# A change to a kernel

A Trainium2 kernel in Tile for eight cores. Each change is traced through the code before it is run; then its result is given, and at the end why.

## The inputs

From the reference program:

~~~python
kernel_name = 'mk_xattn_ffn_d1_seqx_r4_7411a9'
~~~

The reference program's inputs, by name, type and shape, before any split over the cores:

~~~text
x: bfloat16 [2, 512, 256]
ctx_1024: bfloat16 [2, 1024, 256]
L0_xattn_cos: bfloat16 [1024, 32]
L0_xattn_sin: bfloat16 [1024, 32]
L0_xattn_ln_lat_g: bfloat16 [256]
L0_xattn_ln_lat_b: bfloat16 [256]
L0_xattn_ln_ctx_g: bfloat16 [256]
L0_xattn_ln_ctx_b: bfloat16 [256]
L0_xattn_Wq: bfloat16 [256, 1024]
L0_xattn_Wkv: bfloat16 [256, 2048]
L0_xattn_Wo: bfloat16 [1024, 256]
L0_xattn_bo: bfloat16 [256]
L0_ffn_wg: bfloat16 [256, 8]
L0_ffn_W: bfloat16 [8, 256, 256]
L0_ffn_b: bfloat16 [8, 256]
~~~

## The kernel

This version passes the check below.

~~~python
import numpy as np
import concourse.bass as bass
from concourse import mybir
from concourse.masks import make_identity
BF = mybir.dt.bfloat16
F32 = mybir.dt.float32
U32 = mybir.dt.uint32
AF = mybir.ActivationFunctionType
OP = mybir.AluOpType
ET = mybir.EngineType
HD = 64
D = 256
EPS = 1e-5
SHIFT = -60.0
E_HI = float(np.exp(np.float64(11.0 + SHIFT)))
E_LO = float(np.exp(np.float64(-11.0 + SHIFT)))
SCALE = 0.125
NE = 8
CAP = 128.0
GROUPS = [list(range(8))]
ALL = ("core_a", "core_b", "hbm")
def input_shard_spec():
    return {
        "x": ("core_a", ("core_b", "hbm"), None),
        "ctx_1024": ("core_a", ("core_b", "hbm"), None),
        "L0_xattn_Wq": (None, ALL),
    }
def kernel(tc, ins, outs):
    nc = tc.nc
    v, s, g, t, sy = nc.vector, nc.scalar, nc.gpsimd, nc.tensor, nc.sync
    out = outs[0]
    Wkv = ins["L0_xattn_Wkv"]
    with tc.sbuf_pool(name="c", bufs=1) as cp, tc.sbuf_pool(name="w", bufs=2) as wp, \
            tc.psum_pool(name="ps", bufs=1) as pp:
        def big(name):
            return pp.tile([128, 1024], F32, name=name, tag="big", bufs=3)
        def bigb(name):
            return pp.tile([128, 2048], BF, name=name, tag="big", bufs=3)
        def one(name, dt=F32):
            return pp.tile([128, 512 if dt == F32 else 1024], dt, name=name, tag="one", bufs=2)
        x_sb = cp.tile([128, D], BF, name="x_sb")
        ctx_sb = cp.tile([128, 2, D], BF, name="ctx_sb")
        wk_sb = cp.tile([128, 2, 128], BF, name="wk_sb")
        wv_sb = cp.tile([128, 2, 128], BF, name="wv_sb")
        wq_sb = cp.tile([128, 2, 128], BF, name="wq_sb")
        cs_sb = cp.tile([128, 2, 4, 2, 32], BF, name="cs_sb")
        gbr = [cp.tile([4, 128], BF, name=f"gbr{i}") for i in range(2)]
        wo_sb = cp.tile([128, 8, D], BF, name="wo_sb")
        we_sb = [cp.tile([128, 4, 2, D], BF, name=f"we_sb{i}") for i in range(2)]
        weT = cp.tile([128, 2, NE * D], BF, name="weT")
        wg_sb = cp.tile([128, 2, NE], BF, name="wg_sb")
        bo_sb = cp.tile([1, D], BF, name="bo_sb")
        be_sb = cp.tile([1, NE * D], BF, name="be_sb")
        for i, nm in enumerate(("L0_xattn_ln_lat_g", "L0_xattn_ln_lat_b", "L0_xattn_ln_ctx_g", "L0_xattn_ln_ctx_b")):
            j = 2 * (i % 2)
            g.dma_start(out=gbr[i // 2][j:j + 2, :], in_=ins[nm][:].rearrange("(k p) -> k p", p=128))
        pid = sy.partition_id()
        s.dma_start(out=x_sb[:], in_=ins["x"][0, :, :])
        s.dma_start(out=ctx_sb[:], in_=ins["ctx_1024"][0, :, :].rearrange("(p t) d -> p t d", t=2))
        s.preload_act_table_set("natural_log_exp_and_others")
        for a, nm in enumerate(("L0_xattn_cos", "L0_xattn_sin")):
            s.dma_start(out=cs_sb[:, a], in_=ins[nm][:, :].rearrange("(g p t) c -> p g t c", g=4, t=2))
        wkv_v = Wkv[:, :].rearrange("(k p) c -> p k c", p=128)
        sy.dma_start(out=wk_sb[:], in_=wkv_v[:, :, bass.ds(pid * 128, 128)])
        sy.dma_start(out=wq_sb[:], in_=ins["L0_xattn_Wq"][:, :].rearrange("(k p) c -> p k c", p=128))
        sy.dma_start(out=wv_sb[:], in_=wkv_v[:, :, bass.ds(pid * 128 + 1024, 128)])
        we_v = ins["L0_ffn_W"][:, :, :].rearrange("e (q p) h -> p e q h", p=128)
        for e in range(4):
            sy.dma_start(out=we_sb[0][:, e], in_=we_v[:, e])
        sy.dma_start(out=wg_sb[:], in_=ins["L0_ffn_wg"][:, :].rearrange("(k p) e -> p k e", p=128))
        sy.dma_start(out=bo_sb[:], in_=ins["L0_xattn_bo"][:].rearrange("(o d) -> o d", o=1))
        sy.dma_start(out=be_sb[:], in_=ins["L0_ffn_b"][:, :].rearrange("(o e) d -> o (e d)", o=1))
        def late_loads():
            sy.dma_start(out=wo_sb[:], in_=ins["L0_xattn_Wo"][:, :].rearrange("(k p) d -> p k d", p=128))
            sy.dma_start(out=we_sb[1][:], in_=we_v[:, 4:8])
        ident = cp.tile([128, 128], BF, name="ident")
        ones_row = cp.tile([1, 128], BF, name="ones_row")
        eps_c = cp.tile([128, 2], F32, name="eps_c")
        va = [cp.tile([128, 8, 2, HD + 1], BF, name=f"va{b}") for b in range(2)]
        zw = cp.tile([128, 512], BF, name="zw")
        wsw = cp.tile([128, 2, 2, HD], BF, name="wsw")
        csx = cp.tile([128, 2, 2, 4, 4, 32], BF, name="csx")
        cT = [cp.tile([128, 2, 512], BF, name=f"cT{i}") for i in range(2)]
        iota_e = cp.tile([128, NE], F32, name="iota_e")
        Lm = cp.tile([128, 128], BF, name="Lm")
        pmt = cp.tile([128, 16, 128], BF, name="pmt")
        pm = cp.tile([128, 8, 128], BF, name="pm")
        st = cp.tile([128, 3, 6], F32, name="st")
        mv = cp.tile([128, 3, 2], F32, name="mv")
        lnv = cp.tile([128, 3], F32, name="lnv")
        rs = cp.tile([128, 3], F32, name="rs")
        xn = cp.tile([128, 1, D], BF, name="xn")
        ctxn = cp.tile([128, 2, D], BF, name="ctxn")
        xTl = cp.tile([128, 2, 2, 64], BF, name="xTl")
        cTl = [cp.tile([128, 2, 128], BF, name=f"cTl{i}") for i in range(2)]
        xall = [cp.tile([128, 8, 2, 64], BF, name=f"xall{i}") for i in range(2)]
        call = [cp.tile([128, 8, 2, 128], BF, name=f"call{i}") for i in range(2)]
        gbf = [cp.tile([128, 4], F32, name=f"gbf{i}") for i in range(2)]
        qT = [cp.tile([128, 2, 256], BF, name=f"qT{n}") for n in range(2)]
        kT = [[cp.tile([128, 512], BF, name=f"kT{b}{i}") for i in range(2)] for b in range(2)]
        on = [[cp.tile([128, 2, 2, HD], BF, name=f"on{b}{n}") for n in range(2)] for b in range(2)]
        ot = cp.tile([128, 8, 2, 64], BF, name="ot")
        rcv = cp.tile([128, 8, 2, 64], BF, name="rcv")
        oh_all = cp.tile([128, 8, NE], BF, name="oh_all")
        ohb = cp.tile([128, NE], BF, name="ohb")
        fin = cp.tile([128, D], BF, name="fin")
        fin_all = [cp.tile([32, 8, D], BF, name=f"fin_all{b}") for b in range(4)]
        def warm(ps, n):
            for _ in range(n):
                t.matmul(ps, zw[:, 0:128], zw[:], start=True, stop=True)
        def rstd(lo, hi, scale, col):
            s.activation(lnv[:, lo:hi], mv[:, lo:hi, 1], AF.Ln, scale=scale, bias=eps_c[:, col:col + 1])
            s.activation(rs[:, lo:hi], lnv[:, lo:hi], AF.Exp, scale=-0.5)
        def norm(dst, src, i):
            v.tensor_scalar(dst, src, mv[:, i, 0:1], rs[:, i:i + 1], op0=OP.subtract, op1=OP.mult)
        def aff(dst, src, gi, k):
            v.tensor_scalar(dst, src, gbf[gi][:, k:k + 1], gbf[gi][:, 2 + k:3 + k], op0=OP.mult, op1=OP.add)
        def load_gb(gi):
            gps = one("gps", BF)
            t.transpose(gps[:, 0:4], gbr[gi][:], ident[0:4, 0:4])
            v.tensor_copy(gbf[gi][:], gps[:, 0:4])
        def cs_build(eng, a, i):
            src = cs_sb[:, a, :, i].unsqueeze(2).to_broadcast([128, 4, 4, 32])
            if eng is s:
                s.copy(csx[:, i, a], src)
            else:
                eng.tensor_copy(csx[:, i, a], src)
        def cs_transp(i):
            cps = bigb("cps")
            for a in range(2):
                for j in range(4):
                    c = a * 512 + j * 128
                    t.transpose(cps[:, c:c + 128], csx[:, i, a, j].rearrange("p r c -> p (r c)"), ident[:])
            return cps
        def transp(tp, c0, src):
            for k in range(2):
                t.transpose(tp[:, c0 + k * 128:c0 + (k + 1) * 128], src[:, k * 128:(k + 1) * 128], ident[:])
        def we_transp(q, tp):
            for k in range(2):
                for e in range(2):
                    for fq in range(2):
                        c = k * 512 + e * 256 + fq * 128
                        ee = 2 * q + e
                        t.transpose(tp[:, c:c + 128], we_sb[ee // 4][:, ee % 4, fq, k * 128:(k + 1) * 128], ident[:])
        def we_evac(eng, q, tp):
            dst, src = weT[:, :, q * 512:(q + 1) * 512], tp[:, 0:1024].rearrange("p (k n) -> p k n", k=2)
            if eng is s:
                s.copy(dst, src)
            else:
                v.tensor_copy(dst, src)
        def kpair(name):
            kk = big(name)
            return [kk[:, 0:512], kk[:, 512:1024]]
        def mm_k(b, i, kk, g0=0, g1=4):
            n = (g1 - g0) * 128
            for w in range(2):
                for k in range(2):
                    lhs = wk_sb[:, k] if w == 0 else wsw[:, k].rearrange("p h c -> p (h c)")
                    t.matmul(kk[w][:, 0:n], lhs, call[i][:, b * 4 + g0:b * 4 + g1, k], start=k == 0, stop=k == 1)
        def ev_k(b, i, kk, eng, g0=0, g1=4):
            n = (g1 - g0) * 128
            sl = slice(g0 * 128, g1 * 128)
            t1 = wp.tile([128, 2, 512], BF, name="kt1", bufs=2)
            for w in range(2):
                v.tensor_tensor(t1[:, w, 0:n], kk[w][:, 0:n], cT[i][:, w, sl], op=OP.mult)
            eng.tensor_tensor(kT[b][i][:, sl], t1[:, 0, 0:n], t1[:, 1, 0:n], op=OP.add)
        def mm_q(n, qq):
            for b in range(2):
                for k in range(2):
                    t.matmul(qq[:, b * 256:(b + 1) * 256], wq_sb[:, k], xall[n][:, b * 4:(b + 1) * 4, k], start=k == 0, stop=k == 1)
        def ev_q(eng, n, qq):
            dst = qT[n][:].rearrange("p b n -> p (b n)")
            if eng is s:
                s.copy(dst, qq[:, 0:512])
            else:
                v.tensor_copy(dst, qq[:, 0:512])
        def mm_v(b, i, vv):
            for gg in range(4):
                for k in range(2):
                    t.matmul(vv[:, gg * 128:(gg + 1) * 128], call[i][:, b * 4 + gg, k], wv_sb[:, k], start=k == 0, stop=k == 1)
        def ev_v(eng, b, i, vv):
            dst = va[b][:, i * 4:(i + 1) * 4, :, 0:HD]
            src = vv[:, 0:512].rearrange("p (g h c) -> p g h c", g=4, h=2)
            if eng is s:
                s.copy(dst, src)
            else:
                v.tensor_copy(dst, src)
        P = {}
        O = {}
        cnt = {}
        def qk(b, n, i, gp):
            ps = big("sps")
            for u in range(2):
                gg = gp * 2 + u
                for h in range(2):
                    c = h * 512 + u * 256
                    t.matmul(ps[:, c:c + 256], kT[b][i][h * 64:(h + 1) * 64, gg * 128:(gg + 1) * 128],
                             qT[n][h * 64:(h + 1) * 64, b], start=True, stop=True)
            p_sb = wp.tile([128, 2, 2, 256], BF, name="p_sb", bufs=10)
            s.activation(p_sb[:].rearrange("p h i n -> p (h i n)"), ps[:], AF.Exp, scale=SCALE, bias=SHIFT)
            P[b, n, i, gp] = p_sb
        def cl(key):
            v.tensor_scalar(P[key][:], P[key][:], E_HI, E_LO, op0=OP.min, op1=OP.max)
        def av(b, n, i, gp):
            if (b, n) not in O:
                O[b, n] = pp.tile([128, 4, HD + 1], F32, name="ops", tag="one", bufs=2)
                cnt[b, n] = 0
            for h in range(2):
                for u in range(2):
                    for jj in range(2):
                        cnt[b, n] += 1
                        t.matmul(O[b, n][:, jj * 2 + h], P[b, n, i, gp][:, h, u, jj * 128:(jj + 1) * 128], va[b][:, i * 4 + gp * 2 + u, h],
                                 start=cnt[b, n] == 1, stop=cnt[b, n] == 32, skip_group_check=True)
        def fin_o(b, n):
            rz = wp.tile([128, 4, 1], F32, name="rz", bufs=2)
            v.reciprocal(rz[:], O[b, n][:, :, HD:HD + 1])
            v.tensor_tensor(on[b][n][:].rearrange("p j h d -> p (j h) d"), O[b, n][:, :, 0:HD], rz[:].to_broadcast([128, 4, HD]), op=OP.mult)
        def otr(b, n, tp):
            for jj in range(2):
                t.transpose(tp[:, b * 1024 + jj * 128:b * 1024 + (jj + 1) * 128], on[b][n][:, jj].rearrange("p h d -> p (h d)"), ident[:])
            v.tensor_copy(ot[:, b * 4:(b + 1) * 4, n], tp[:, b * 1024:b * 1024 + 256].rearrange("p (s f) -> p s f", f=64))
        with tc.manual_schedule(engines={ET.PE, ET.Activation, ET.DVE, ET.Pool}):
            make_identity(nc, ident[:])
            v.memset(zw[:], 0.0)
            v.memset(ones_row[:], 1.0)
            v.memset(eps_c[:, 0:1], EPS)
            v.memset(eps_c[:, 1:2], EPS * EPS)
            for b in range(2):
                v.memset(va[b][:, :, :, HD:HD + 1], 1.0)
            shared = [xall[0][:], xall[1][:], call[0][:], call[1][:], rcv[:], oh_all[:], fin_all[0][:], fin_all[1][:], fin_all[2][:], fin_all[3][:]]
            with tc.collective(replica_groups=GROUPS, shared_outs=shared, sems=10) as cc:
                def bcast(i, dst, src):
                    cc.remote_dma_broadcast_einops(dst[:], src, remote_sem=cc.sems[i], repeat="R p k n -> S p R k n")
                    cc.wait_inc(cc.sems[i], 16, acquire=[dst[:]])
                def a2a():
                    cc.remote_dma_broadcast_einops(rcv[:], ot[:], remote_sem=cc.sems[3], rearrange="R p S n f -> S p R n f")
                    cc.wait_inc(cc.sems[3], 16, acquire=[rcv[:]])
                wu = big("wu")
                warm(wu[:, 0:512], 8)
                cs_build(g, 0, 1)
                cs_build(g, 1, 1)
                v.bn_stats(st[:, 0], x_sb[:])
                v.bn_aggr(mv[:, 0], st[:, 0])
                rstd(0, 1, 1.0 + EPS, 1)
                v.bn_stats(st[:, 1], ctx_sb[:, 0])
                v.bn_stats(st[:, 2], ctx_sb[:, 1])
                norm(xn[:, 0], x_sb[:], 0)
                v.bn_aggr(mv[:, 1], st[:, 1])
                v.bn_aggr(mv[:, 2], st[:, 2])
                rstd(1, 3, 1.0, 0)
                cs_build(s, 0, 0)
                cs_build(s, 1, 0)
                load_gb(0)
                tpx = one("tpx", BF)
                transp(tpx, 0, xn[:, 0])
                for k in range(2):
                    aff(xTl[:, :, k], tpx[:, k * 128:(k + 1) * 128].rearrange("p (u n) -> p u n", u=2), 0, k)
                bcast(0, xall[0], xTl[:, 0])
                norm(ctxn[:, 0], ctx_sb[:, 0], 1)
                load_gb(1)
                norm(ctxn[:, 1], ctx_sb[:, 1], 2)
                warm(wu[:, 0:512], 1)
                for i in range(2):
                    tpc = one("tpc", BF)
                    transp(tpc, 0, ctxn[:, i])
                    for k in range(2):
                        aff(cTl[i][:, k], tpc[:, k * 128:(k + 1) * 128], 1, k)
                    bcast(1 + i, call[i], cTl[i][:])
                bcast(8, xall[1], xTl[:, 1])
                g.tensor_copy(wsw[:, :, :, 32:64], wk_sb[:].rearrange("p k (h c) -> p k h c", h=2)[:, :, :, 0:32])
                g.tensor_scalar(wsw[:, :, :, 0:32], wk_sb[:].rearrange("p k (h c) -> p k h c", h=2)[:, :, :, 32:64], -1.0, None, op0=OP.mult)
                for i in range(2):
                    cps = cs_transp(i)
                    s.copy(cT[i][:], cps[:, 0:1024].rearrange("p (a n) -> p a n", a=2))
                for q in range(2):
                    tp = one("wtp", BF)
                    we_transp(q, tp)
                    we_evac(v, q, tp)
                g.iota(iota_e[:], pattern=[[1, NE]], base=0, channel_multiplier=0, allow_small_or_imprecise_dtypes=True)
                g.memset(Lm[:], 1.0)
                g.affine_select(out=Lm[:], in_=Lm[:], compare_op=OP.is_ge, fill=0.0, base=-1,
                                pattern=[[1, 128]], channel_multiplier=-1)
                g.memset(pmt[:, 0:8], 1.0)
                g.memset(pmt[:, 8:16], 0.0)
                order = [(0, 0, 0, 0), (0, 0, 0, 1), (1, 0, 0, 0), (1, 0, 0, 1), (0, 0, 1, 0), (0, 0, 1, 1), (1, 0, 1, 0), (1, 0, 1, 1)]
                order += [(b, 1, i, gp) for b in range(2) for i in range(2) for gp in range(2)]
                L = len(order)
                qq = big("qq0")
                mm_q(0, qq)
                ev_q(s, 0, qq)
                ka = kpair("ka")
                mm_k(0, 0, ka, 0, 2)
                kb = kpair("kb")
                mm_k(0, 0, kb, 2, 4)
                kc = [one("kc0"), one("kc1")]
                mm_k(1, 0, kc)
                kcs = cp.tile([128, 2, 512], BF, name="kcs")
                for w in range(2):
                    s.copy(kcs[:, w], kc[w][:, 0:512])
                ev_k(0, 0, ka, v, 0, 2)
                qk(*order[0])
                ev_k(0, 0, kb, v, 2, 4)
                qk(*order[1])
                kd = kpair("kd")
                mm_k(0, 1, kd)
                v.tensor_tensor(kcs[:], kcs[:], cT[0][:], op=OP.mult)
                v.tensor_tensor(kT[1][0][:], kcs[:, 0], kcs[:, 1], op=OP.add)
                ke = [one("ke0"), one("ke1")]
                mm_k(1, 1, ke)
                ev_k(0, 1, kd, v)
                v.memset(wo_sb[0:1, 0, 0:1], 0.0)
                v.memset(we_sb[1][0:1, 0, 0, 0:1], 0.0)
                late_loads()
                ev_k(1, 1, ke, v)
                def f_v(b, i, eng, pool=big):
                    vv = pool("vv")
                    mm_v(b, i, vv)
                    ev_v(eng, b, i, vv)
                def f_q():
                    qq = big("qq1")
                    mm_q(1, qq)
                    ev_q(s, 1, qq)
                def f_we(q):
                    tp = one("wtp", BF)
                    we_transp(q, tp)
                    we_evac(s, q, tp)
                ys = []
                def f_y0():
                    ys.append(big(f"y{len(ys)}"))
                    for c in range(2):
                        e = (len(ys) - 1) * 2 + c
                        t.matmul(ys[-1][:, c * 512:(c + 1) * 512], ones_row[:], be_sb[:, e * 512:(e + 1) * 512], start=True, stop=False)
                otp = {}
                def f_otr(b, n):
                    otp[b, n] = bigb("otp")
                    otr(b, n, otp[b, n])
                mid = {0: [lambda: f_v(0, 0, s)], 1: [lambda: f_v(1, 0, s)], 2: [f_q],
                       3: [lambda: f_v(0, 1, v)], 4: [lambda: f_v(1, 1, v)],
                       10: [lambda: f_otr(0, 0)], 12: [lambda: f_otr(1, 0)], 14: [f_y0]}
                post = {8: [lambda: fin_o(0, 0)], 9: [lambda: fin_o(1, 0)], 14: [lambda: fin_o(0, 1)]}
                avq = []
                for m in range(L):
                    if m + 2 < L:
                        qk(*order[m + 2])
                    for f in mid.get(m, []):
                        f()
                    cl(order[m])
                    for f in post.get(m, []):
                        f()
                    if m == 9:
                        g.tensor_copy(pm[:], pmt[:, bass.ds(8 - g.partition_id(), 8), :])
                    avq.append(order[m])
                    lag = 3 if m < 6 else (2 if m < L - 1 else 1)
                    while len(avq) >= lag:
                        av(*avq.pop(0))
                fin_o(1, 1)
                f_otr(0, 1)
                f_otr(1, 1)
                a2a()
                x1 = one("x1")
                t.matmul(x1[:, 0:D], ident[:], x_sb[:], start=True, stop=False)
                f_we(2)
                f_y0()
                f_we(3)
                for r in range(8):
                    for n in range(2):
                        t.matmul(x1[n * 64:(n + 1) * 64, 0:D], rcv[:, r, n], wo_sb[:, r], start=False, stop=False, skip_group_check=True)
                t.matmul(x1[:, 0:D], ones_row[:], bo_sb[:], start=False, stop=True)
                wu = big("wu2")
                warm(wu[:, 512:1024], 5)
                st2 = cp.tile([128, 6], F32, name="st2")
                mv2 = cp.tile([128, 2], F32, name="mv2")
                ln2 = cp.tile([128, 1], F32, name="ln2")
                rs2 = cp.tile([128, 1], F32, name="rs2")
                h_sb = cp.tile([128, D], BF, name="h_sb")
                x1s = cp.tile([128, D], F32, name="x1s")
                hT = cp.tile([128, 2, 128], BF, name="hT")
                v.bn_stats(st2[:], x1[:, 0:D])
                v.bn_aggr(mv2[:], st2[:])
                s.activation(ln2[:], mv2[:, 1:2], AF.Ln, bias=eps_c[:, 0:1])
                s.activation(rs2[:], ln2[:], AF.Exp, scale=-0.5)
                v.tensor_scalar(h_sb[:], x1[:, 0:D], mv2[:, 0:1], rs2[:], op0=OP.subtract, op1=OP.mult)
                s.copy(x1s[:], x1[:, 0:D])
                tp = one("htp", BF)
                for k in range(2):
                    t.transpose(tp[:, k * 128:(k + 1) * 128], h_sb[:, k * 128:(k + 1) * 128], ident[:])
                v.tensor_copy(hT[:].rearrange("p k n -> p (k n)"), tp[:, 0:256])
                lg = wu
                for k in range(2):
                    t.matmul(lg[:, 0:NE], hT[:, k], wg_sb[:, k], start=k == 0, stop=k == 1)
                ysb = cp.tile([128, NE * D], BF, name="ysb")
                for c in range(4):
                    for k in range(2):
                        t.matmul(ys[c // 2][:, (c % 2) * 512:(c % 2 + 1) * 512], hT[:, k], weT[:, k, c * 512:(c + 1) * 512], start=False, stop=k == 1)
                m8 = cp.tile([128, 8], F32, name="m8")
                i8 = cp.tile([128, 8], U32, name="i8")
                nm = cp.tile([128, 1], F32, name="nm")
                esum = cp.tile([128, 1], F32, name="esum")
                ej = cp.tile([128, NE], F32, name="ej")
                gate = cp.tile([128, 1], F32, name="gate")
                ohf = cp.tile([128, NE], F32, name="ohf")
                ohg = cp.tile([128, NE], F32, name="ohg")
                dg = cp.tile([128, NE, 128], BF, name="dg")
                v.max(m8[:], lg[:, 0:NE])
                v.max_index(i8[:], m8[:], lg[:, 0:NE])
                v.tensor_scalar(ohb[:], iota_e[:], i8[:, 0:1], None, op0=OP.is_equal)
                cc.remote_dma_broadcast_einops(oh_all[:], ohb[:], remote_sem=cc.sems[5], repeat="R p e -> S p R e")
                cc.wait_inc(cc.sems[5], 16, acquire=[oh_all[:]])
                def ysb_evac(eng, c):
                    sl = slice(c * 512, (c + 1) * 512)
                    src = ys[c // 2][:, (c % 2) * 512:(c % 2 + 1) * 512]
                    if eng is s:
                        s.copy(ysb[:, sl], src)
                    else:
                        v.tensor_copy(ysb[:, sl], src)
                yo = one("yo")
                loc = one("loc")
                def sel(e):
                    t.matmul(yo[:, 0:D], dg[:, e], ysb[:, e * D:(e + 1) * D], start=e == 0, stop=e == NE - 1)
                v.tensor_scalar(ohf[:], iota_e[:], i8[:, 0:1], None, op0=OP.is_equal)
                v.tensor_scalar(nm[:], m8[:, 0:1], -1.0, None, op0=OP.mult)
                ysb_evac(s, 0)
                s.activation(ej[:], lg[:, 0:NE], AF.Exp, bias=nm[:], accum_out=esum[:])
                for e in range(NE):
                    v.tensor_scalar(dg[:, e], ident[:], ohf[:, e:e + 1], None, op0=OP.mult)
                ysb_evac(s, 1)
                ysb_evac(s, 2)
                v.reciprocal(gate[:], esum[:])
                v.tensor_scalar(ohg[:], ohf[:], gate[:], None, op0=OP.mult)
                ysb_evac(v, 3)
                t.matmul(loc[:, 0:NE], Lm[:], ohb[:], start=True, stop=False)
                for e in range(4):
                    sel(e)
                for c in range(8):
                    t.matmul(loc[:, 0:NE], pm[:, c], oh_all[:, c], start=False, stop=c == 7)
                for e in range(4, 8):
                    sel(e)
                kj = cp.tile([128, NE], F32, name="kj")
                kg = cp.tile([128, 1], F32, name="kg")
                v.scalar_tensor_tensor(kj[:], loc[:, 0:NE], CAP, ohg[:], op0=OP.is_lt, op1=OP.mult, accum_out=kg[:])
                v.scalar_tensor_tensor(fin[:], yo[:, 0:D], kg[:], x1s[:], op0=OP.mult, op1=OP.add)
                fsem = [4, 6, 7, 9]
                for b in range(4):
                    cc.remote_dma_broadcast_einops(fin_all[b][:], fin[b * 32:(b + 1) * 32, :], remote_sem=cc.sems[fsem[b]], repeat="R p f -> S p R f")
                for b in range(4):
                    cc.wait_inc(cc.sems[fsem[b]], 16, acquire=[fin_all[b][:]])
        out_v = out[:, :, :].rearrange("b (j u i) f -> u i (b j) f", u=4, i=32)
        for b in range(4):
            eng = sy if b % 2 == 0 else s
            eng.dma_start(out=out_v[b], in_=fin_all[b][:])
~~~

## The check

Each version is built for the chip and then run in the instruction-level simulator with its race detector on. The run must end, and the outputs must be finite and agree with the reference within bounds. A version can fail by a data race, a semaphore race, a deadlock, NaN or inf, wrong values, a read of memory that it has not written, or a refusal by the build. The simulator fills memory that was never written with NaN and refuses most reads of bytes that still belong to an earlier tile. Tile gives a tile its slot at its first write; tiles of one tag take their slots in the order in which the code first writes them, while other ready work may be reordered; a deadlock over slots is found when the kernel is built.

## Change 1, to the kernel above

~~~diff
--- before.py
+++ after.py
@@ -51,15 +51,15 @@
         wg_sb = cp.tile([128, 2, NE], BF, name="wg_sb")
         bo_sb = cp.tile([1, D], BF, name="bo_sb")
         be_sb = cp.tile([1, NE * D], BF, name="be_sb")
-        for i, nm in enumerate(("L0_xattn_ln_lat_g", "L0_xattn_ln_lat_b", "L0_xattn_ln_ctx_g", "L0_xattn_ln_ctx_b")):
+        for i, nm in ((2, "L0_xattn_ln_ctx_g"), (3, "L0_xattn_ln_ctx_b"), (0, "L0_xattn_ln_lat_g"), (1, "L0_xattn_ln_lat_b")):
             j = 2 * (i % 2)
             g.dma_start(out=gbr[i // 2][j:j + 2, :], in_=ins[nm][:].rearrange("(k p) -> k p", p=128))
         pid = sy.partition_id()
+        s.dma_start(out=ctx_sb[:], in_=ins["ctx_1024"][0, :, :].rearrange("(p t) d -> p t d", t=2))
         s.dma_start(out=x_sb[:], in_=ins["x"][0, :, :])
-        s.dma_start(out=ctx_sb[:], in_=ins["ctx_1024"][0, :, :].rearrange("(p t) d -> p t d", t=2))
-        s.preload_act_table_set("natural_log_exp_and_others")
         for a, nm in enumerate(("L0_xattn_cos", "L0_xattn_sin")):
             s.dma_start(out=cs_sb[:, a], in_=ins[nm][:, :].rearrange("(g p t) c -> p g t c", g=4, t=2))
+        s.preload_act_table_set("natural_log_exp_and_others")
         wkv_v = Wkv[:, :].rearrange("(k p) c -> p k c", p=128)
         sy.dma_start(out=wk_sb[:], in_=wkv_v[:, :, bass.ds(pid * 128, 128)])
         sy.dma_start(out=wq_sb[:], in_=ins["L0_xattn_Wq"][:, :].rearrange("(k p) c -> p k c", p=128))
@@ -237,45 +237,50 @@
                     cc.wait_inc(cc.sems[3], 16, acquire=[rcv[:]])
                 wu = big("wu")
                 warm(wu[:, 0:512], 8)
-                cs_build(g, 0, 1)
-                cs_build(g, 1, 1)
-                v.bn_stats(st[:, 0], x_sb[:])
-                v.bn_aggr(mv[:, 0], st[:, 0])
-                rstd(0, 1, 1.0 + EPS, 1)
-                v.bn_stats(st[:, 1], ctx_sb[:, 0])
-                v.bn_stats(st[:, 2], ctx_sb[:, 1])
-                norm(xn[:, 0], x_sb[:], 0)
-                v.bn_aggr(mv[:, 1], st[:, 1])
-                v.bn_aggr(mv[:, 2], st[:, 2])
-                rstd(1, 3, 1.0, 0)
-                cs_build(s, 0, 0)
-                cs_build(s, 1, 0)
-                load_gb(0)
-                tpx = one("tpx", BF)
-                transp(tpx, 0, xn[:, 0])
-                for k in range(2):
-                    aff(xTl[:, :, k], tpx[:, k * 128:(k + 1) * 128].rearrange("p (u n) -> p u n", u=2), 0, k)
-                bcast(0, xall[0], xTl[:, 0])
-                norm(ctxn[:, 0], ctx_sb[:, 0], 1)
-                load_gb(1)
-                norm(ctxn[:, 1], ctx_sb[:, 1], 2)
-                warm(wu[:, 0:512], 1)
-                for i in range(2):
+                cs_build(g, 0, 0)
+                cs_build(g, 1, 0)
+                def ln_gather(i):
                     tpc = one("tpc", BF)
                     transp(tpc, 0, ctxn[:, i])
                     for k in range(2):
                         aff(cTl[i][:, k], tpc[:, k * 128:(k + 1) * 128], 1, k)
-                    bcast(1 + i, call[i], cTl[i][:])
+                v.bn_stats(st[:, 1], ctx_sb[:, 0])
+                v.bn_aggr(mv[:, 1], st[:, 1])
+                rstd(1, 2, 1.0, 0)
+                v.bn_stats(st[:, 2], ctx_sb[:, 1])
+                v.bn_stats(st[:, 0], x_sb[:])
+                norm(ctxn[:, 0], ctx_sb[:, 0], 1)
+                v.bn_aggr(mv[:, 0], st[:, 0])
+                v.bn_aggr(mv[:, 2], st[:, 2])
+                rstd(0, 1, 1.0 + EPS, 1)
+                rstd(2, 3, 1.0, 0)
+                load_gb(1)
+                ln_gather(0)
+                bcast(1, call[0], cTl[0][:])
+                cs_build(s, 0, 1)
+                cs_build(s, 1, 1)
+                warm(wu[:, 0:512], 1)
+                load_gb(0)
+                norm(xn[:, 0], x_sb[:], 0)
+                tpx = one("tpx", BF)
+                transp(tpx, 0, xn[:, 0])
+                norm(ctxn[:, 1], ctx_sb[:, 1], 2)
+                for k in range(2):
+                    aff(xTl[:, :, k], tpx[:, k * 128:(k + 1) * 128].rearrange("p (u n) -> p u n", u=2), 0, k)
+                bcast(0, xall[0], xTl[:, 0])
                 bcast(8, xall[1], xTl[:, 1])
+                cps0 = cs_transp(0)
+                s.copy(cT[0][:], cps0[:, 0:1024].rearrange("p (a n) -> p a n", a=2))
+                ln_gather(1)
+                bcast(2, call[1], cTl[1][:])
                 g.tensor_copy(wsw[:, :, :, 32:64], wk_sb[:].rearrange("p k (h c) -> p k h c", h=2)[:, :, :, 0:32])
                 g.tensor_scalar(wsw[:, :, :, 0:32], wk_sb[:].rearrange("p k (h c) -> p k h c", h=2)[:, :, :, 32:64], -1.0, None, op0=OP.mult)
-                for i in range(2):
-                    cps = cs_transp(i)
-                    s.copy(cT[i][:], cps[:, 0:1024].rearrange("p (a n) -> p a n", a=2))
-                for q in range(2):
-                    tp = one("wtp", BF)
-                    we_transp(q, tp)
-                    we_evac(v, q, tp)
+                warm(wu[:, 0:512], 3)
+                cps1 = cs_transp(1)
+                s.copy(cT[1][:], cps1[:, 0:1024].rearrange("p (a n) -> p a n", a=2))
+                tp = one("wtp", BF)
+                we_transp(0, tp)
+                we_evac(v, 0, tp)
                 g.iota(iota_e[:], pattern=[[1, NE]], base=0, channel_multiplier=0, allow_small_or_imprecise_dtypes=True)
                 g.memset(Lm[:], 1.0)
                 g.affine_select(out=Lm[:], in_=Lm[:], compare_op=OP.is_ge, fill=0.0, base=-1,
~~~

### Trace

1. The hunks, in order.
 - Gain/bias loads: the loop goes from enumeration order to (2, 3, 0, 1); it writes `gbr[1]`, then `gbr[0]`.
 - Loads on the scalar queue: `ctx_sb` now precedes `x_sb`, and the table preload moves behind the cos/sin loads.
 - `cs_build`: gpsimd takes index 0 and scalar takes index 1, in `csx`.
 - Layer norm: new order over `st`, `mv`, `lnv`, `rs`, with `rstd` split into (1,2), (0,1), (2,3). New helper `ln_gather(i)` uses tag "one".
 - Broadcasts: issued in the order 1, 0, 8, 2 on `cc.sems`.
 - `cs_transp(0)` moves ahead of `ln_gather(1)`. Three more `warm` matmuls into `wu` stand before `cps1`, tag "big".
 - Early expert transposes: the loop `for q in range(2)` becomes a single `we_transp(0, tp)` and `we_evac(v, 0, tp)`, writing `weT`.

2. Gain/bias loads. For i=2, j=0, so `gbr[1][0:2]`; i=3 gives `gbr[1][2:4]`; i=0 gives `gbr[0][0:2]`; i=1 gives `gbr[0][2:4]`. The index travels with the name, so g stays in rows 0-1 and b in rows 2-3. In `aff`, the scale is `gbf[gi][:, k]` and the bias is `gbf[gi][:, 2 + k]`, which matches. `load_gb(1)` precedes `ln_gather(0)`, whose `aff` takes gi=1; `load_gb(0)` precedes the `aff` on `xTl`, which takes gi=0.

3. Scalar queue. The preload of `natural_log_exp_and_others` still precedes the first `rstd`, which is inside the later block. The swapped loads write different tiles, and their readers get their semaphores from Tile. No dependency is lost.

4. Statistics. Does every `norm` have its own column of `mv` and `rs` by then?
 - Column 1: `bn_stats(st[:, 1])`, `bn_aggr(mv[:, 1])`, `rstd(1, 2, 1.0, 0)`, then `norm(ctxn[:, 0], ..., 1)`.
 - Column 0: `bn_stats(st[:, 0])`, `bn_aggr(mv[:, 0])`, `rstd(0, 1, 1.0 + EPS, 1)`, then `norm(xn[:, 0], ..., 0)`.
 - Column 2: stats, aggr, `rstd(2, 3, 1.0, 0)`, then `norm(ctxn[:, 1], ..., 2)`.
 The scale and eps column per row agree with the earlier version: latent with 1+EPS and column 1, context with 1.0 and column 0. In vector order, `norm` for column 1 waits on scalar's `rstd(1,2)`, which needs only the earlier `bn_aggr(mv[:, 1])`; there is no cycle.

5. `csx`. Gpsimd writes `csx[:, 0, a]` and scalar writes `csx[:, 1, a]`, for both a. `cs_transp(0)` reads index 0 after gpsimd's two copies; `cs_transp(1)` reads index 1 after scalar's two. The operands are SBUF on both engines, so gpsimd's lack of a PSUM path does not matter. All four slices are still written.

6. Tag "one", 2 slots. First writes on the tensor engine are now: gps(1) in slot A, tpc(0) in B, gps(0) in A, tpx in B, tpc(1) in A, wtp in B. gps(0) needs the vector copy of gps(1), which is traced before it. tpx needs both `aff` reads of tpc(0), traced inside `ln_gather(0)`. tpc(1) needs the copy of gps(0), and wtp needs the two `aff` reads of tpx. Vector runs copy, aff, aff, copy, norm, norm, aff, aff in the same sequence, so each release precedes the claim in program order. With one wtp fewer, kc0 and kc1 take A (tpc(1) released) and B (wtp released by `we_evac(v, 0, tp)`). No deadlock is seen.

7. Tag "big", 3 slots of 4 KiB. `wu` holds slot 0, `cps0` slot 1, `cps1` slot 2. The three added `warm` matmuls use `wu` before `qq0`, which takes a slot released by `wu`'s last use or by the `cT[0]` copy. Then `ka` takes the other of these two slots, and `kb` slot 2 after the `cT[1]` copy. `cps0[:, 0:1024]` lies within 2048 bf16 elements. `warm` writes only bank 0 of `wu`, with start and stop both true, so no open group is disturbed.

8. Broadcasts. Could two increments meet one wait? The indices 0, 1, 2 and 8 are each used once and the rest are 3, 5, 4, 6, 7, 9; all ten differ. `xTl[:, 0]` and `xTl[:, 1]` are written by the two `aff` calls before both sends, and `cTl[i]` by `ln_gather(i)` before send 1+i. All cores run the same order. Each wait names its own destination in `acquire`, and its readers `mm_q`, `mm_k` and `mm_v` come later.

9. `weT`, which has shape [128, 2, 2048]. `we_evac` writes `weT[:, :, q * 512:(q + 1) * 512]`. The earlier version wrote q=0 and q=1 in the removed loop, and q=2 and q=3 by `f_we(2)` and `f_we(3)`. The changed version writes q=0 here, columns 0-511. Does q=1 turn up elsewhere? `mid` has keys 0, 1, 2, 3, 4, 10, 12 and 14, holding only `f_v`, `f_q`, `f_otr` and `f_y0`; `post` holds only `fin_o`. After the loop stand `f_we(2)`, `f_y0()`, `f_we(3)`. No `f_we(1)` exists in the unchanged text and no hunk adds one.

10. The reader: `for c in range(4)` with `weT[:, k, c * 512:(c + 1) * 512]`. At c=0 it reads 0-511, written. At c=1 it reads 512-1023 for k=0 and k=1: 2 × 1024 bytes per partition with no writer at all. At c=2 and c=3 it reads 1024-2047, written by the late calls. No DMA, memset or remote write names `weT`; `weT` is not in `shared` either.

11. Can that read be harmless? The moving operand at c=1 is memory holding the simulator's NaN fill. It accumulates into `ys[0][:, 512:1024]`, which `ysb_evac(s, 1)` copies to columns 512-1023 of `ysb`. `sel(2)` and `sel(3)` multiply these by `dg`; even a zero in `dg` times NaN is NaN, so every token's `yo` would be spoiled, not just those routed to experts 2 and 3. The read is unconditional on every core.

12. Weighing. The load, statistic, slot and semaphore changes close with the lines cited. The dropped q=1 transpose leaves half a megabyte-scale tensor's quarter unwritten, and the c=1 matmul meets it on every schedule. More exactly, the missing part is 2 KiB per partition, 256 KiB in all. The expected first failure is the read of never-written `weT` bytes; NaN in the output is the nearest alternative label.

Verdict before the run: it reads memory that it has not written, or goes out of bounds (chance of passing: 3 in 100).

### Result

The version read memory that it had not written, or went out of bounds.

~~~text
concourse.bass_interp.WorkerFailure: Worker process crashed during simulation: 1 (exit code 1), 2 (exit code 1), 3 (exit code 1), 5 (exit code 1), 6 (exit code 1), 7 (exit code 1), 8 (exit code 1)
Worker 1 raised RuntimeError: Attempt to read data for sbuf tensor weT_114 (id: 17) accessed memory that's uninitialized
(The other workers' errors are in this exception's `raised`, and on stderr.)
~~~

## Trying a fix

Steps 9 and 10 found it: the message's `weT_114` is `weT`, whose columns 512-1023 lost their writer with q=1. The repair must write them before the c=1 matmul; beside `f_we(2)` the early section stays as short as the change made it.

~~~diff
--- before.py
+++ after.py
@@ -365,4 +365,5 @@
                 x1 = one("x1")
                 t.matmul(x1[:, 0:D], ident[:], x_sb[:], start=True, stop=False)
+                f_we(1)
                 f_we(2)
                 f_y0()
~~~

`f_we(1)` reads experts 2 and 3 from `we_sb[0]`, loaded early, and fills columns 512-1023. All four quarters then have writers. The new risk is tag "one": `x1` holds one slot while three `wtp` tiles pass through the other, the first after `fin_o(1, 1)`, each later one after the scalar copy before it. That chain has no cycle. A race in the reordered broadcasts, hidden by the first fault, remains possible but unlikely. Chance of passing: 90 in 100.

The patched version passed the check.

The run confirms that the missing writer was the whole fault under this check; the patched version was not run on a chip. The patch cures it: `weT` gets its data before c=1 reads it. It keeps the change's order and gives up nothing of it, though q=1 now takes tensor and scalar work after `a2a()`. Restoring `for q in range(2)` in the early section would also mend it.

## Why change 1 failed

The rule comes from the check: bytes must be written before they are read. Before the change, the second trip of `for q in range(2)` supplied these columns.

A chip would be harmed too, by the code (not run): experts 2 and 3 would be computed from whatever SBUF held, so tokens routed to them come out wrong. If the leftovers hold NaN or inf, `sel` spreads it to other tokens.

The trace in hindsight. The forecast was right. Steps 9 and 10 decided it, and they hold. Step 12's "half a megabyte-scale tensor's quarter" is loose: `weT` is 1 MiB and a quarter of it, 256 KiB, is missing. The patched version keeps the new load, layer-norm and broadcast order and the slot order up to `x1`, then adds one tile of tag "one". Under the simulator, its pass agrees with steps 2 to 8, which found no fault in those parts.

To carry over. When a loop that fills slices of one buffer is cut down or moved, list every index still written, across later helper calls and schedule tables, against every slice the consumer reads.
